# Pass 2 moved from single-image to image-pair transfers: six double-size places, a 64-partition output layout, and four spread buffers picked one image further ahead

A Trainium2 kernel in raw Bass, reviewed for correctness before it was run.

## The reference

~~~python
import numpy as np
import jax
import jax.numpy as jnp
def _softmax(x, axis=-1):
    return jax.nn.softmax(x, axis=axis)
def _gelu(x):
    return jax.nn.gelu(x, approximate=True)
def _silu(x):
    return jax.nn.silu(x)
def _sigmoid(x):
    return jax.nn.sigmoid(x)
def _layernorm(x, axis=-1, eps=1e-5):
    m = jnp.mean(x, axis=axis, keepdims=True)
    v = jnp.var(x, axis=axis, keepdims=True)
    return (x - m) / jnp.sqrt(v + eps)
def _scatter_add(tgt, idx, src, axis=0):
    return tgt.at[idx].add(src)
def _segment_sum(src, seg, n):
    return jax.ops.segment_sum(src, seg, n)
kernel_name = 'mk_conv_seq_d1_conv_nchw32_8a6eb4'
def setup_inputs(seed: int = 0):
    np.random.seed(seed)
    _w = jnp.asarray
    def _rec_inputs():
        import jax
        import jax.numpy as jnp
        _gk = jax.random.key(seed)
        x = -7.109e-05 + 0.9999 * jax.random.normal(jax.random.fold_in(_gk, 1), (8, 32, 512, 512), jnp.float32)
        return x
    x = _rec_inputs()
    def _L0_conv_setup():
        import jax, jax.numpy as jnp
        import numpy as np
        from jax import lax
        _H = np.array([0.11154074335008017, 0.4946238903983854, 0.7511339080215775, 0.3152503517092432, -0.22626469396516913, -0.12976686756709563, 0.09750160558707936, 0.02752286553001629, -0.031582039318031156, 0.0005538422009938016, 0.004777257511010651, -0.00107730108499558])
        _L = 12
        _RLO = _H
        _RHI = _H[::-1].copy()
        _RHI[1::2] *= -1.0
        _ANA = np.stack([_RLO, _RHI])
        _SYN = np.stack([_RLO[::-1], _RHI[::-1]])
        _LEVEL = 4
        def _afb1d(x, axis):
            x = jnp.moveaxis(x, axis, -1)
            N = x.shape[-1]
            out = (N + _L - 1) // 2
            p = 2 * (out - 1) - N + _L
            pad = [(0, 0)] * (x.ndim - 1) + [(p // 2, (p + 1) // 2)]
            xp = jnp.pad(x, pad, mode='symmetric')
            lead = xp.shape[:-1]
            xf = xp.reshape(-1, 1, xp.shape[-1])
            k = jnp.asarray(_ANA, x.dtype)[:, None, :]
            y = lax.conv_general_dilated(xf, k, (2,), 'VALID', dimension_numbers=('NCH', 'OIH', 'NCH'))
            y = y.reshape(*lead, 2, out)
            lo = jnp.moveaxis(y[..., 0, :], -1, axis)
            hi = jnp.moveaxis(y[..., 1, :], -1, axis)
            return (lo, hi)
        def _sfb1d(lo, hi, axis):
            lo = jnp.moveaxis(lo, axis, -1)
            hi = jnp.moveaxis(hi, axis, -1)
            lead = lo.shape[:-1]
            N = lo.shape[-1]
            xf = jnp.stack([lo.reshape(-1, N), hi.reshape(-1, N)], axis=1)
            k = jnp.asarray(_SYN, lo.dtype)[None, :, :]
            y = lax.conv_general_dilated(xf, k, (1,), [(1, 1)], lhs_dilation=(2,), dimension_numbers=('NCH', 'OIH', 'NCH'))
            y = y[:, 0].reshape(*lead, 2 * N + 2 - _L)
            return jnp.moveaxis(y, -1, axis)
        def _dwt2(x, J):
            ll, yh = (x, [])
            for _ in range(J):
                lo, hi = _afb1d(ll, -1)
                ll, lh = _afb1d(lo, -2)
                hl, hh = _afb1d(hi, -2)
                yh.append(jnp.stack([lh, hl, hh], axis=2))
            return (ll, yh)
        def _idwt2(yl, yh):
            ll = yl
            for h in yh[::-1]:
                if ll.shape[-2] > h.shape[-2]:
                    ll = ll[..., :-1, :]
                if ll.shape[-1] > h.shape[-1]:
                    ll = ll[..., :-1]
                lo = _sfb1d(ll, h[:, :, 0], -2)
                hi = _sfb1d(h[:, :, 1], h[:, :, 2], -2)
                ll = _sfb1d(lo, hi, -1)
            return ll
        key = jax.random.key(seed)
        k0, k1, k2 = jax.random.split(key, 3)
        B, CIN, COUT, HW = (8, 32, 32, 512)
        HC = 42
        scale = 1.0 / (CIN * COUT)
        x = jax.random.normal(k0, (B, CIN, HW, HW), dtype=jnp.float32)
        w_yl = scale * jax.random.uniform(k1, (CIN, COUT, HC, HC), dtype=jnp.float32)
        w_yh = scale * jax.random.uniform(k2, (CIN, COUT, 3, HC, HC), dtype=jnp.float32)
        return {'x': x, 'w_yl': w_yl, 'w_yh': w_yh}
    _L0_conv_all = _L0_conv_setup()
    _L0_conv_in = {k: v for k, v in _L0_conv_all.items() if k in ('w_yl', 'w_yh', )}
    del _L0_conv_all
    return {
        "x": x,
        "L0_conv_w_yl": _L0_conv_in["w_yl"],
        "L0_conv_w_yh": _L0_conv_in["w_yh"],
    }
def reference(x, L0_conv_w_yl, L0_conv_w_yh):
    import jax
    import jax.numpy as jnp
    def _L0_conv_ref(x, w_yl, w_yh):
        import jax, jax.numpy as jnp
        import numpy as np
        from jax import lax
        _H = np.array([0.11154074335008017, 0.4946238903983854, 0.7511339080215775, 0.3152503517092432, -0.22626469396516913, -0.12976686756709563, 0.09750160558707936, 0.02752286553001629, -0.031582039318031156, 0.0005538422009938016, 0.004777257511010651, -0.00107730108499558])
        _L = 12
        _RLO = _H
        _RHI = _H[::-1].copy()
        _RHI[1::2] *= -1.0
        _ANA = np.stack([_RLO, _RHI])
        _SYN = np.stack([_RLO[::-1], _RHI[::-1]])
        _LEVEL = 4
        def _afb1d(x, axis):
            x = jnp.moveaxis(x, axis, -1)
            N = x.shape[-1]
            out = (N + _L - 1) // 2
            p = 2 * (out - 1) - N + _L
            pad = [(0, 0)] * (x.ndim - 1) + [(p // 2, (p + 1) // 2)]
            xp = jnp.pad(x, pad, mode='symmetric')
            lead = xp.shape[:-1]
            xf = xp.reshape(-1, 1, xp.shape[-1])
            k = jnp.asarray(_ANA, x.dtype)[:, None, :]
            y = lax.conv_general_dilated(xf, k, (2,), 'VALID', dimension_numbers=('NCH', 'OIH', 'NCH'))
            y = y.reshape(*lead, 2, out)
            lo = jnp.moveaxis(y[..., 0, :], -1, axis)
            hi = jnp.moveaxis(y[..., 1, :], -1, axis)
            return (lo, hi)
        def _sfb1d(lo, hi, axis):
            lo = jnp.moveaxis(lo, axis, -1)
            hi = jnp.moveaxis(hi, axis, -1)
            lead = lo.shape[:-1]
            N = lo.shape[-1]
            xf = jnp.stack([lo.reshape(-1, N), hi.reshape(-1, N)], axis=1)
            k = jnp.asarray(_SYN, lo.dtype)[None, :, :]
            y = lax.conv_general_dilated(xf, k, (1,), [(1, 1)], lhs_dilation=(2,), dimension_numbers=('NCH', 'OIH', 'NCH'))
            y = y[:, 0].reshape(*lead, 2 * N + 2 - _L)
            return jnp.moveaxis(y, -1, axis)
        def _dwt2(x, J):
            ll, yh = (x, [])
            for _ in range(J):
                lo, hi = _afb1d(ll, -1)
                ll, lh = _afb1d(lo, -2)
                hl, hh = _afb1d(hi, -2)
                yh.append(jnp.stack([lh, hl, hh], axis=2))
            return (ll, yh)
        def _idwt2(yl, yh):
            ll = yl
            for h in yh[::-1]:
                if ll.shape[-2] > h.shape[-2]:
                    ll = ll[..., :-1, :]
                if ll.shape[-1] > h.shape[-1]:
                    ll = ll[..., :-1]
                lo = _sfb1d(ll, h[:, :, 0], -2)
                hi = _sfb1d(h[:, :, 1], h[:, :, 2], -2)
                ll = _sfb1d(lo, hi, -1)
            return ll
        yl, yh = _dwt2(x, _LEVEL)
        yl_out = jnp.einsum('bixy,ioxy->boxy', yl, w_yl)
        yh_out = yh[:-1] + [jnp.einsum('bicxy,iocxy->bocxy', yh[-1], w_yh)]
        return _idwt2(yl_out, yh_out)
    def _gn(v, G=16, eps=1e-5):
        B_, C_, H_, W_ = v.shape
        g = v.reshape(B_, G, C_ // G, H_, W_)
        m = jnp.mean(g, axis=(2, 3, 4), keepdims=True)
        s = jnp.var(g, axis=(2, 3, 4), keepdims=True)
        return ((g - m) / jnp.sqrt(s + eps)).reshape(v.shape)
    def _ln_c(v, eps=1e-6):
        m = jnp.mean(v, axis=1, keepdims=True)
        s = jnp.var(v, axis=1, keepdims=True)
        return (v - m) / jnp.sqrt(s + eps)
    def _ln_t(v, eps=1e-5):
        m = jnp.mean(v, axis=-1, keepdims=True)
        s = jnp.var(v, axis=-1, keepdims=True)
        return (v - m) / jnp.sqrt(s + eps)
    def _to_tokens(v):
        B_, C_, H_, W_ = v.shape
        return v.reshape(B_, C_, H_ * W_).transpose(0, 2, 1)
    def _from_tokens(t, like):
        B_, C_, H_, W_ = like.shape
        return t.transpose(0, 2, 1).reshape(B_, C_, H_, W_)
    x = _L0_conv_ref(x, L0_conv_w_yl, L0_conv_w_yh)
    return x
_drawn_inputs = setup_inputs
def setup_inputs(seed=0):
    import zlib
    import numpy as np
    out = dict(_drawn_inputs(seed))
    spreads = {}
    factors = {'L0_conv_w_yl': 200.0, 'L0_conv_w_yh': 200.0}
    for name, (base, spread) in spreads.items():
        noise = np.random.default_rng([zlib.crc32(name.encode()), seed]).standard_normal(out[name].shape)
        drawn = base * np.exp(spread * noise) if base else spread * noise
        out[name] = jnp.asarray(drawn.astype(out[name].dtype))
    for name, factor in factors.items():
        out[name] = (out[name] * factor).astype(out[name].dtype)
    return out
~~~

## The kernel before

This version passed the check below.

~~~python
from contextlib import ExitStack
import numpy as np
import concourse.bass as bass
from concourse import mybir
from concourse.alu_op_type import AluOpType as ALU
F32 = mybir.dt.float32
P = 128
BATCH, CHANNELS, SIZE = 8, 32, 512
IMAGES = BATCH * CHANNELS
ROW_RUN = SIZE // P
SEGS = SIZE // P
BANDS, COEFS = 2, 42
ROWS = BANDS * COEFS
NEAR, STEP3, TILE = 25, 16, 32
SLOTS = 8
TURNS = IMAGES // SLOTS
TURNS_BATCH = CHANNELS // SLOTS
GROUP = 4
HALVES = SLOTS // GROUP
Q = 4
LINES = ROWS // Q
FULL = LINES // 4
STEPS = FULL + 1
U = 14
PARTS = ROWS // U
QB = Q * BATCH
W_CHUNK = U * 4 * CHANNELS
LEFT = (U, U // 2)
PIECES = len(LEFT) + PARTS * FULL
RING = 4
ROUNDS = PIECES // RING
TURNED = {1: 0, 2: 1, 4: 2, 5: 3, 7: 4, 8: 5}
IDLE = ROUNDS + 1 - STEPS
EARLY = 6
WARM = 9
LO = np.array([0.11154074335008017, 0.4946238903983854, 0.7511339080215775, 0.3152503517092432,
               -0.22626469396516913, -0.12976686756709563, 0.09750160558707936, 0.02752286553001629,
               -0.031582039318031156, 0.0005538422009938016, 0.004777257511010651, -0.00107730108499558])
TAPS = len(LO)
HI = LO[::-1] * np.where(np.arange(TAPS) % 2, -1.0, 1.0)
LEVELS = 4
def analysis(n, taps):
    out = (n + TAPS - 1) // 2
    pad = (2 * (out - 1) - n + TAPS) // 2
    m = np.zeros((out, n))
    for r in range(out):
        for k in range(TAPS):
            c = 2 * r + k - pad
            c = -1 - c if c < 0 else c
            c = 2 * n - 1 - c if c >= n else c
            m[r, c] += taps[k]
    return m
def synthesis(n, taps):
    m = np.zeros((2 * n + 2 - TAPS, n))
    for s in range(m.shape[0]):
        for r in range(n):
            k = s + TAPS - 2 - 2 * r
            if 0 <= k < TAPS:
                m[s, r] = taps[k]
    return m
def low(levels):
    a, s, sizes = np.eye(SIZE), np.eye(SIZE), [SIZE]
    for _ in range(levels):
        a = analysis(sizes[-1], LO) @ a
        s = s @ synthesis(a.shape[0], LO)[:sizes[-1]]
        sizes.append(a.shape[0])
    return a, s, sizes[-1]
A3H, A4, A3W = 0, 128, 464
SW, SH, EYE, NEG = 592, 1104, 1616, 1744
CONSTS = NEG + 32
def constants():
    a, s, n = low(LEVELS - 1)
    last = np.concatenate([analysis(n, t) for t in (LO, HI)])
    back = np.concatenate([s @ synthesis(COEFS, t)[:n] for t in (LO, HI)], axis=1)
    c = np.zeros((P, CONSTS))
    for g in range(SEGS):
        part = slice(TILE * g, TILE * g + TILE)
        near = slice(STEP3 * g, STEP3 * g + NEAR)
        for r in range(ROW_RUN):
            at = A3H + TILE * r
            c[part, at:at + NEAR] = a[near, P * g + r:P * g + P:ROW_RUN].T
        for m in range(GROUP):
            turned = TILE * ((g + m) % SEGS)
            c[turned:turned + NEAR, A4 + ROWS * m:A4 + ROWS * (m + 1)] = last[:, near].T
        at = A3W + TILE * g
        c[:, at:at + NEAR] = a[near, P * g:P * g + P].T
    c[:ROWS, SW:SW + SIZE] = back.T
    for r in range(ROW_RUN):
        c[:ROWS, SH + P * r:SH + P * r + P] = back[r::ROW_RUN].T
    c[:, EYE:EYE + P] = np.eye(P)
    c[:, NEG:NEG + 32] = -np.tile(np.eye(32), (4, 1))
    return c.astype(np.float32)
def lines(s):
    return 4 if s else 1
def first_row(s):
    return 4 * Q * (s - 1) if s else 4 * Q * FULL
def last_piece(s):
    return len(LEFT) + PARTS * s - 1
def wavelet_mix_kernel(nc, x, w_full, w_left, consts, out):
    x_rows = x.rearrange("b i (p r) w -> (b i) p r w", r=ROW_RUN)
    out_rows = out.rearrange("b i (p r) w -> (b i) p r w", r=ROW_RUN)
    with ExitStack() as ctx:
        def sb(name, shape):
            return ctx.enter_context(nc.sbuf_tensor(name, shape, F32))
        def sem(name):
            return ctx.enter_context(nc.semaphore(name))
        def sems(name, n):
            return [sem(f"{name}{i}") for i in range(n)]
        const = sb("const", [P, CONSTS])
        x_sb = sb("x_sb", [P, SLOTS, ROW_RUN, SIZE])
        mix_sb = sb("mix_sb", [P, STEPS, 4, ROWS, BATCH])
        pick = sb("pick", [P, 2, ROWS])
        spread = sb("spread", [P, 2, SIZE])
        first_stage = const[:, 0:Q * ROWS]
        assert Q * ROWS <= SW
        IMAGE = ROW_RUN * SIZE
        AT_W = 2 * IMAGE + CHANNELS * ROWS
        AT_DIAG = AT_W + RING * W_CHUNK
        AT_EARLY = 21232 - IMAGE
        work = sb("work", [P, AT_EARLY + IMAGE])
        along_h = work[:, 0:IMAGE].rearrange("p (m w) -> p m w", m=GROUP)
        at = IMAGE
        turned = work[:, at:at + SEGS * GROUP * ROWS].rearrange("p (k m r) -> p k m r", k=SEGS, m=GROUP)
        at += SEGS * GROUP * ROWS
        third = work[:, at:at + GROUP * ROWS]
        assert at + GROUP * ROWS <= 2 * IMAGE
        coef = work[:, 2 * IMAGE:AT_W].rearrange("p (r i) -> p r i", i=CHANNELS)
        w_sb = work[:, AT_W:AT_DIAG].rearrange("p (a n) -> p a n", a=RING)
        diag = work[:, AT_DIAG:AT_DIAG + 2 * 4 * U * QB].rearrange("p (a l u n) -> p a l u n", a=2, l=4, u=U)
        assert AT_DIAG + 2 * 4 * U * QB <= AT_EARLY
        early = [0, IMAGE, AT_EARLY] + [AT_W + IMAGE * e for e in range(EARLY - 3)]
        early = [work[:, e:e + IMAGE].rearrange("p (r w) -> p r w", r=ROW_RUN) for e in early]
        APART = -(-(AT_W + IMAGE * (EARLY - 3) - 2 * IMAGE) // ROWS)
        at = 2 * IMAGE + (APART + CHANNELS) * ROWS
        delta = work[:, 2 * IMAGE:at].rearrange("p (a r) -> p a r", r=ROWS)
        assert at + STEPS * Q * ROWS <= AT_EARLY
        stage = work[:, at:at + STEPS * Q * ROWS].rearrange("p (v r) -> p v r", v=STEPS)
        ps = ctx.enter_context(nc.psum_tensor("ps", [P, 8, 512], F32))
        LAST_BANKS = (4, 5, 6, 7, 3, 2)
        def diag_of(k):
            return diag[:, k % 2, :, 0:LEFT[k] if k < len(LEFT) else U]
        def lines_of(k):
            if k < len(LEFT):
                at = 4 * LEFT[0] * k
                return mix_sb[:, 0, 0, at:at + 4 * LEFT[k]].rearrange("p (l u) b -> p l u b", l=4)
            v, c = divmod(k - len(LEFT), PARTS)
            return mix_sb[:, v + 1, :, U * c:U * c + U]
        def sums_of(k):
            u = LEFT[k] if k < len(LEFT) else U
            of = ps[:, k % RING, 0:u * QB].rearrange("p (u q b) -> p q u b", q=Q, b=BATCH)
            if k >= len(LEFT):
                v, c = divmod(k - len(LEFT), PARTS)
                return [(mix_sb[:, v + 1, :, U * c:U * c + U], of)]
            at = 4 * LEFT[0] * k
            return [(mix_sb[0:CHANNELS, 0, :, at + u * l:at + u * l + u], of[32 * l:32 * l + 32]) for l in range(4)]
        const_loaded = sem("const_loaded")
        more_loaded = sem("more_loaded")
        cleared = sem("cleared")
        pass1_cleared = sem("pass1_cleared")
        diag_cleared = sem("diag_cleared")
        x_loaded = sems("x_loaded", SLOTS)
        x_reloaded = sems("x_reloaded", SLOTS)
        h_done = sems("h_done", HALVES)
        h_begun = sem("h_begun")
        h_copied = sem("h_copied")
        t_done = sem("t_done")
        t_copied = sem("t_copied")
        w_done = sem("w_done")
        w_copied = sem("w_copied")
        c_done = sem("c_done")
        c_copied = sem("c_copied")
        m_done = sem("m_done")
        m_copied = sem("m_copied")
        w_loaded = sems("w_loaded", RING)
        low_built = sems("low_built", 2)
        high_built = sems("high_built", 2)
        mixed = sems("mixed", 2)
        mixed_copied = sem("mixed_copied")
        first_staged = sem("first_staged")
        staged = sem("staged")
        d_done = sem("d_done")
        d_copied = sem("d_copied")
        picked = sems("picked", 2)
        s_done = sems("s_done", 2)
        s_copied = sems("s_copied", 2)
        o_done = sems("o_done", 2)
        added = sems("added", 2)
        x_stored = sems("x_stored", SLOTS)
        early_loaded = sems("early_loaded", EARLY)
        early_stored = sem("early_stored")
        block = ctx.enter_context(nc.Block())
        @block.gpsimd
        def _(pool):
            nc.gpsimd.memset(work[:, IMAGE:AT_W], 0.0).then_inc(pass1_cleared, 1)
            nc.gpsimd.memset(mix_sb[:, 0], 0.0).then_inc(cleared, 1)
            nc.gpsimd.memset(pick[:], 0.0).then_inc(cleared, 1)
            nc.gpsimd.memset(spread[:], 0.0).then_inc(cleared, 1)
            def refill(c, t, first):
                pool.wait_ge(x_stored[c], 16 * (t - (c < EARLY)))
                pool.dma_start(x_sb[:, c], x_rows[first + c]).then_inc(x_reloaded[c], 16)
            for c in range(SLOTS):
                if c < EARLY:
                    refill(c, 2, IMAGES - 3 * SLOTS)
                else:
                    refill(c, 1, IMAGES - 2 * SLOTS)
            for c in range(EARLY, SLOTS):
                refill(c, 2, IMAGES - 3 * SLOTS)
            with pool.Fori(3, TURNS) as t:
                first = t * -SLOTS + (IMAGES - SLOTS)
                for c in range(SLOTS):
                    refill(c, t, first)
        @block.sync
        def _(sp):
            sp.dma_start(const[:, 0:SW], consts[:, 0:SW]).then_inc(const_loaded, 16)
            for c in range(SLOTS):
                sp.dma_start(x_sb[:, c], x_rows[c]).then_inc(x_loaded[c], 16)
                if c == GROUP - 1:
                    sp.dma_start(const[:, SW:CONSTS], consts[:, SW:CONSTS]).then_inc(more_loaded, 16)
            with sp.Fori(1, TURNS) as t:
                for c in range(SLOTS):
                    if c % GROUP == 0:
                        sp.wait_ge(h_done[c // GROUP], t)
                    sp.dma_start(x_sb[:, c], x_rows[SLOTS * t + c]).then_inc(x_loaded[c], 16)
            def load_w(k):
                c = k % RING
                if k < len(LEFT):
                    u = LEFT[k]
                    sp.dma_start(w_sb[:, c, 0:u * 4 * CHANNELS], w_left[k, :, 0:u * 4 * CHANNELS]).then_inc(w_loaded[c], 16)
                else:
                    sp.dma_start(w_sb[:, c], w_full[k - len(LEFT)]).then_inc(w_loaded[c], 16)
            def piece_mixed(k):
                sp.wait_ge(mixed[k % 2], k // 2 + 1)
            def load_early(e):
                sp.dma_start(early[e], x_rows[IMAGES - 2 * SLOTS + e]).then_inc(early_loaded[e], 16)
            for k in range(RING):
                load_w(k)
            load_early(2)
            sp.wait_ge(t_done, TURNS * SLOTS)
            load_early(0)
            sp.wait_ge(c_done, TURNS * HALVES + 1)
            load_early(1)
            for k in range(RING, PIECES):
                piece_mixed(k - RING)
                load_w(k)
            for e in range(3, EARLY):
                piece_mixed(PIECES - RING + e - 3)
                piece_mixed(PIECES - RING + e - 2)
                load_early(e)
            def store(c, t, first):
                sp.wait_ge(added[1], SLOTS * t + c + 2)
                sp.dma_start(out_rows[first + c], x_sb[:, c]).then_inc(x_stored[c], 16)
            for c in range(SLOTS):
                store(c, 0, IMAGES - SLOTS)
            for c in range(SLOTS):
                if c < EARLY:
                    sp.wait_ge(added[1], SLOTS + c + 2)
                    sp.dma_start(out_rows[IMAGES - 2 * SLOTS + c], early[c]).then_inc(early_stored, 16)
                else:
                    store(c, 1, IMAGES - 2 * SLOTS)
            with sp.Fori(2, TURNS) as t:
                first = t * -SLOTS + (IMAGES - SLOTS)
                for c in range(SLOTS):
                    store(c, t, first)
            sp.wait_ge(early_stored, 16 * EARLY)
            for c in range(SLOTS):
                sp.wait_ge(x_stored[c], 16 * (TURNS - (c < EARLY)))
        @block.tensor
        def _(pe):
            for a in range(2):
                pe.sem_inc(o_done[a], 1)
            pe.sem_inc(d_copied, 1)
            for c in range(RING):
                pe.sem_inc(mixed_copied, 1)
            pe.sem_inc(h_copied, 1)
            pe.sem_inc(t_copied, 1)
            pe.sem_inc(c_copied, 1)
            pe.wait_ge(const_loaded, 16)
            for n in range(WARM):
                nc.tensor.matmul(ps[:, 7], const[:, 0:P], const[:, 0:SIZE], start=True, stop=True)
            def h_stage(a, t):
                n = HALVES * t + a
                for m in range(GROUP):
                    pe.wait_ge(x_loaded[GROUP * a + m], 16 * (t + 1))
                pe.wait_ge(h_copied, GROUP * n + 1)
                pe.sem_inc(h_begun, 1)
                for r in range(ROW_RUN):
                    for g in range(SEGS):
                        part = slice(TILE * g, TILE * g + TILE)
                        for m in range(GROUP):
                            to = TILE * ((g + m) % SEGS)
                            last = nc.tensor.matmul(ps[to:to + TILE, m], const[part, A3H + TILE * r:A3H + TILE * r + TILE],
                                                    x_sb[part, GROUP * a + m, r], start=r == 0, stop=r == ROW_RUN - 1)
                last.then_inc(h_done[a], 1)
            def turn_stage(a, t, m):
                n = GROUP * (HALVES * t + a) + m
                pe.wait_ge(h_copied, n + 2)
                if m >= 2:
                    pe.wait_ge(t_copied, n)
                else:
                    pe.wait_ge(t_copied, GROUP * (HALVES * t + a) + 1)
                for k in range(SEGS):
                    last = nc.tensor.matmul(ps[:, 4 + m % 2, ROWS * k:ROWS * k + ROWS], along_h[:, m, P * k:P * k + P],
                                            const[:, A4 + ROWS * m:A4 + ROWS * (m + 1)], start=True, stop=True)
                last.then_inc(t_done, 1)
            def w_stage(n, before=None):
                pe.wait_ge(t_copied, GROUP * n + 1)
                if before is not None:
                    pe.wait_ge(m_copied, STEPS * before + STEPS)
                for k in range(SEGS):
                    at = A3W + TILE * k
                    last = nc.tensor.matmul(ps[TILE * k:TILE * k + TILE, 6, 0:GROUP * ROWS], const[:, at:at + TILE],
                                            turned[:, k].rearrange("p m r -> p (m r)"), start=True, stop=True)
                last.then_inc(w_done, 1)
            def last_stage(n):
                pe.wait_ge(w_copied, n + 1)
                pe.wait_ge(c_copied, n + 1)
                nc.tensor.matmul(ps[0:ROWS, 7, 0:GROUP * ROWS], const[:, A4:A4 + ROWS], third,
                                 start=True, stop=True).then_inc(c_done, 1)
            def channels_stage(v, b, bank=None):
                if v == 0:
                    pe.wait_ge(c_copied, CHANNELS // GROUP * b + 2)
                    pe.wait_ge(more_loaded, 16)
                if bank is None:
                    bank = 6 + v % 2
                    if v >= 2:
                        pe.wait_ge(m_copied, STEPS * b + v - 1)
                for n in range(lines(v)):
                    h = first_row(v) + Q * n
                    last = nc.tensor.matmul(ps[:, bank, P * n:P * n + ROWS],
                                            coef[0:ROWS, h:h + Q].rearrange("p q i -> p (q i)"),
                                            const[0:ROWS, EYE:EYE + ROWS], start=True, stop=True, is_transpose=True)
                last.then_inc(m_done, 1)
            def turn1(t, batch=None):
                for a in range(HALVES):
                    n = HALVES * t + a
                    h_stage(a, t)
                    w_stage(n, before=batch if a else None)
                    turn_stage(a, t, 0)
                    last_stage(n)
                    for m in range(1, GROUP):
                        turn_stage(a, t, m)
                        if batch is not None and a == 0:
                            channels_stage(2 * m - 2, batch)
                            channels_stage(2 * m - 1, batch)
            pe.wait_ge(pass1_cleared, 1)
            with pe.Fori(0, BATCH) as b:
                turn1(TURNS_BATCH * b, batch=b)
                with pe.Fori(1, TURNS_BATCH) as r:
                    turn1(TURNS_BATCH * b + r)
            w_stage(HALVES * TURNS)
            last_stage(HALVES * TURNS)
            for v in range(STEPS):
                channels_stage(v, BATCH, LAST_BANKS[v])
            def mix(j, i):
                a = j % 2
                w = w_sb[:, j].rearrange("p (u l o) -> p u l o", u=U, l=4)
                pe.wait_ge(low_built[a], RING // 2 * i + j // 2 + 1)
                pe.wait_ge(high_built[a], RING // 2 * i + j // 2 + 1)
                pe.wait_ge(mixed_copied, RING * i + j + 1)
                if j >= 2:
                    pe.wait_ge(m_copied, STEPS * BATCH + STEPS)
                for l in range(4):
                    nc.tensor.matmul(ps[32 * l:32 * l + 32, j, 0:U * QB], const[:, NEG:NEG + CHANNELS],
                                     diag[:, a, l].rearrange("p u n -> p (u n)"), start=True, stop=False)
                pe.wait_ge(w_loaded[j], 16 * i + 16)
                for u in range(U):
                    for l in range(4):
                        last = nc.tensor.matmul(ps[32 * l:32 * l + 32, j, QB * u:QB * u + QB],
                                                w[:, u, l], diag[:, a, l, u], start=False, stop=u == U - 1)
                last.then_inc(mixed[a], 1)
            def first_coefs(i):
                pe.wait_ge(first_staged, i + 1)
                pe.wait_ge(d_copied, i + 1)
                for q in range(Q):
                    last = nc.tensor.matmul(ps[0:ROWS, 6, P * q:P * q + P], first_stage[:, ROWS * q:ROWS * (q + 1)],
                                            const[:, EYE:EYE + P], start=True, stop=True, is_transpose=True)
                last.then_inc(d_done, 1)
            with pe.Fori(0, ROUNDS) as i:
                mix(0, i)
                mix(1, i)
                first_coefs(i)
                mix(2, i)
                mix(3, i)
            first_coefs(ROUNDS)
            def coefs_stage(v, k):
                pe.wait_ge(staged, STEPS * (k - 1) + v + 1)
                pe.wait_ge(d_copied, STEPS * k + v + IDLE)
                for q in range(Q):
                    last = nc.tensor.matmul(ps[0:ROWS, 6 + v % 2, P * q:P * q + P],
                                            stage[:, v, ROWS * q:ROWS * (q + 1)], const[:, EYE:EYE + P],
                                            start=True, stop=True, is_transpose=True)
                last.then_inc(d_done, 1)
            def spread_stage(c, t):
                p, n = c % 2, SLOTS // 2 * t + c // 2
                pe.wait_ge(picked[p], n + 1)
                pe.wait_ge(s_copied[p], n + 1)
                nc.tensor.matmul(ps[0:ROWS, p], pick[:, p], const[:, SW:SW + SIZE],
                                 start=True, stop=True).then_inc(s_done[p], 1)
            def out_stage(c, t):
                p, n = c % 2, SLOTS * t + c
                pe.wait_ge(s_copied[p], SLOTS // 2 * t + c // 2 + 2)
                for half in range(2):
                    pe.wait_ge(added[half], n + 1)
                    for k in (2 * half, 2 * half + 1):
                        last = nc.tensor.matmul(ps[:, 2 + k], const[:, SH + P * k:SH + P * k + P], spread[:, p],
                                                start=True, stop=True)
                    last.then_inc(o_done[half], 1)
            def turn2(t, last=False, batch=None):
                for c in range(SLOTS):
                    if c < SLOTS - 1:
                        spread_stage(c + 1, t)
                    elif not last:
                        spread_stage(0, t + 1)
                    out_stage(c, t)
                    if batch is not None and 1 <= c <= 3:
                        coefs_stage(2 * (c - 1), batch)
                        coefs_stage(2 * (c - 1) + 1, batch)
            pe.wait_ge(cleared, 4)
            spread_stage(0, 0)
            with pe.Fori(0, BATCH - 1) as k:
                with pe.Fori(0, TURNS_BATCH - 1) as r:
                    turn2(TURNS_BATCH * k + r)
                turn2(TURNS_BATCH * k + TURNS_BATCH - 1, batch=k + 1)
            with pe.Fori(TURNS - TURNS_BATCH, TURNS - 1) as t:
                turn2(t)
            turn2(TURNS - 1, last=True)
        @block.scalar
        def _(act):
            for a in range(2):
                act.sem_inc(s_copied[a], 1)
            act.wait_ge(cleared, 3)
            nc.scalar.copy(spread[:, 0, 0:1], spread[:, 1, 0:1]).then_inc(cleared, 1)
            def copy_h(a, t, m):
                act.wait_ge(h_done[a], t + 1)
                nc.scalar.copy(along_h[:, m], ps[:, m]).then_inc(h_copied, 1)
            def copy_c(n):
                i = (GROUP * n + CHANNELS - GROUP) & (CHANNELS - GROUP)
                act.wait_ge(c_done, n + 1)
                nc.scalar.copy(coef[0:ROWS, :, bass.ds(i, GROUP)],
                               ps[0:ROWS, 7, 0:GROUP * ROWS].rearrange("p (m r) -> p r m", m=GROUP),
                               ).then_inc(c_copied, 1)
            def copy_m(v, b, bank=None):
                n = lines(v)
                if bank is None:
                    bank = 6 + v % 2
                act.wait_ge(m_done, STEPS * b + v + 1)
                nc.scalar.copy(mix_sb[:, v, 0:n, :, (b + BATCH - 1) & (BATCH - 1)],
                               ps[:, bank, 0:P * n].rearrange("p (l r) -> p l r", l=n)[:, :, 0:ROWS],
                               ).then_inc(m_copied, 1)
            def turn1(t, batch=None):
                for a in range(HALVES):
                    for m in range(GROUP):
                        copy_h(a, t, m)
                    copy_c(HALVES * t + a)
                    if batch is not None and a == 0:
                        for v in range(STEPS):
                            copy_m(v, batch)
            with act.Fori(0, BATCH) as b:
                turn1(TURNS_BATCH * b, batch=b)
                with act.Fori(1, TURNS_BATCH) as r:
                    turn1(TURNS_BATCH * b + r)
            copy_c(HALVES * TURNS)
            def build_high(k):
                a, part = k % 2, slice(32 * (Q - 1), 32 * Q)
                if k >= 2:
                    act.wait_ge(mixed[a], k // 2)
                nc.scalar.copy(diag_of(k)[part, :, :, BATCH * (Q - 1):BATCH * Q], lines_of(k)[part]).then_inc(high_built[a], 1)
            def copy_mixed(k):
                act.wait_ge(mixed[k % 2], k // 2 + 1)
                for to, of in sums_of(k):
                    last = nc.scalar.copy(to, of)
                last.then_inc(mixed_copied, 1)
            def copy_first(v, i):
                act.wait_ge(mixed_copied, RING + last_piece(v) + 1)
                act.wait_ge(d_done, i)
                nc.scalar.copy(first_stage[:].rearrange("p (q r) -> p q r", q=Q), mix_sb[:, v, :, :, BATCH - 1],
                               ).then_inc(first_staged, 1)
            def copy_delta(v, k, done):
                n, h = lines(v), first_row(v)
                bank = (6 + v % 2) if done is None else 6
                act.wait_ge(d_done, STEPS * k + v + 1 + IDLE if done is None else done)
                to = delta[0:ROWS, bass.ds(APART * (k & 1), CHANNELS), h:h + Q * n]
                of = ps[0:ROWS, bank].rearrange("p (q l o) -> p o l q", q=Q, l=4)[:, :, 0:n]
                nc.scalar.copy(to.rearrange("p o (l q) -> p o l q", q=Q), of).then_inc(d_copied, 1)
            act.wait_ge(diag_cleared, 2)
            copy_m(0, BATCH, LAST_BANKS[0])
            act.wait_ge(m_copied, STEPS * BATCH + 1)
            build_high(0)
            build_high(1)
            for v in range(1, STEPS):
                copy_m(v, BATCH, LAST_BANKS[v])
            act.wait_ge(m_copied, STEPS * BATCH + STEPS)
            for k in range(PIECES):
                if k % RING == 0 and k // RING not in TURNED:
                    act.sem_inc(first_staged, 1)
                if k + 2 < PIECES:
                    build_high(k + 2)
                copy_mixed(k)
                i, j = divmod(k, RING)
                if j == 2:
                    if i in TURNED:
                        copy_delta(TURNED[i], 0, i + 1)
                    else:
                        act.wait_ge(d_done, i + 1)
                        act.sem_inc(d_copied, 1)
                for at, v in TURNED.items():
                    if k == last_piece(v):
                        copy_first(v, at)
            def copy_stage(v, k):
                nc.scalar.copy(stage[:, v].rearrange("p (q r) -> p q r", q=Q), mix_sb[:, v, :, :, BATCH - 1 - k],
                               ).then_inc(staged, 1)
            def pick_image(c, t):
                p, n = c % 2, SLOTS // 2 * t + c // 2
                o = APART * ((t >> 2) & 1) + CHANNELS - SLOTS - SLOTS * (t & 3) + c
                act.wait_ge(s_done[p], n)
                nc.scalar.copy(pick[0:ROWS, p], delta[0:ROWS, o]).then_inc(picked[p], 1)
            def copy_spread(c, t):
                p, n = c % 2, SLOTS // 2 * t + c // 2
                act.wait_ge(s_done[p], n + 1)
                act.wait_ge(o_done[1], SLOTS * t + c)
                nc.scalar.copy(spread[0:ROWS, p], ps[0:ROWS, p]).then_inc(s_copied[p], 1)
            def turn2(t, last=False, batch=None):
                for c in range(SLOTS):
                    if batch is not None and 2 <= c <= 4:
                        copy_delta(2 * (c - 2), batch, None)
                        copy_delta(2 * (c - 2) + 1, batch, None)
                    if c < SLOTS - 2:
                        pick_image(c + 2, t)
                    elif not last:
                        if batch is not None and c == SLOTS - 2:
                            act.wait_ge(d_copied, STEPS * (batch + 1) + IDLE + 1)
                        pick_image(c + 2 - SLOTS, t + 1)
                    if c < SLOTS - 1:
                        copy_spread(c + 1, t)
                    elif not last:
                        copy_spread(0, t + 1)
                    if batch is not None and c <= 2:
                        copy_stage(2 * c, batch)
                        copy_stage(2 * c + 1, batch)
            copy_delta(FULL, 0, ROUNDS + 1)
            act.wait_ge(d_copied, STEPS + IDLE + 1)
            pick_image(0, 0)
            pick_image(1, 0)
            copy_spread(0, 0)
            with act.Fori(0, BATCH - 1) as k:
                with act.Fori(0, TURNS_BATCH - 1) as r:
                    turn2(TURNS_BATCH * k + r)
                turn2(TURNS_BATCH * k + TURNS_BATCH - 1, batch=k + 1)
            with act.Fori(TURNS - TURNS_BATCH, TURNS - 1) as t:
                turn2(t)
            turn2(TURNS - 1, last=True)
        @block.vector
        def _(dve):
            for a in range(2):
                dve.sem_inc(added[a], 1)
            nc.vector.memset(diag[:], 0.0).then_inc(diag_cleared, 1)
            nc.vector.memset(w_sb[:, 1, LEFT[1] * 4 * CHANNELS:W_CHUNK], 0.0).then_inc(diag_cleared, 1)
            def copy_turned(a, t, m):
                dve.wait_ge(t_done, GROUP * (HALVES * t + a) + m + 1)
                nc.vector.tensor_copy(turned[:, :, m], ps[:, 4 + m % 2, 0:SEGS * ROWS].rearrange("p (k r) -> p k r", k=SEGS),
                                      ).then_inc(t_copied, 1)
            def copy_w(n):
                dve.wait_ge(w_done, n + 1)
                nc.vector.tensor_copy(third, ps[:, 6, 0:GROUP * ROWS]).then_inc(w_copied, 1)
            def turn1(t):
                for a in range(HALVES):
                    copy_w(HALVES * t + a)
                    for m in range(GROUP):
                        copy_turned(a, t, m)
            with dve.Fori(0, TURNS) as t:
                turn1(t)
            copy_w(HALVES * TURNS)
            def build_low(k):
                a = k % 2
                if k >= 2:
                    dve.wait_ge(mixed[a], k // 2)
                for q in range(Q - 1):
                    part = slice(32 * q, 32 * q + 32)
                    last = nc.vector.tensor_copy(diag_of(k)[part, :, :, BATCH * q:BATCH * (q + 1)], lines_of(k)[part])
                last.then_inc(low_built[a], 1)
            dve.wait_ge(diag_cleared, 2)
            dve.wait_ge(m_copied, STEPS * BATCH + 1)
            build_low(0)
            build_low(1)
            dve.wait_ge(m_copied, STEPS * BATCH + STEPS)
            for k in range(2, PIECES):
                build_low(k)
            def add(c, t, rows):
                for half in range(2):
                    dve.wait_ge(o_done[half], SLOTS * t + c + 2)
                    part = rows[:, 2 * half:2 * half + 2]
                    nc.vector.tensor_tensor(part, ps[:, 2 + 2 * half:4 + 2 * half], part,
                                            ALU.add).then_inc(added[half], 1)
            for c in range(SLOTS):
                add(c, 0, x_sb[:, c])
            for c in range(SLOTS):
                if c < EARLY:
                    dve.wait_ge(early_loaded[c], 16)
                    add(c, 1, early[c])
                else:
                    dve.wait_ge(x_reloaded[c], 16)
                    add(c, 1, x_sb[:, c])
            with dve.Fori(2, TURNS) as t:
                for c in range(SLOTS):
                    dve.wait_ge(x_reloaded[c], 16 * (t - (c < EARLY)))
                    add(c, t, x_sb[:, c])
def kernel(x, L0_conv_w_yl, L0_conv_w_yh):
    import concourse.bacc as bacc
    from concourse.bass_utils import run_bass_kernel_spmd
    w = np.concatenate([np.asarray(L0_conv_w_yl)[:, :, None], np.asarray(L0_conv_w_yh)], axis=2)
    w = w.reshape(CHANNELS, CHANNELS, BANDS, BANDS, COEFS, COEFS)
    w = w.transpose(0, 1, 3, 4, 2, 5).reshape(CHANNELS, CHANNELS, LINES, Q, PARTS, U)
    w = w.transpose(2, 4, 3, 0, 5, 1)
    full = w[:4 * FULL].reshape(FULL, 4, PARTS, P, U, CHANNELS).transpose(0, 2, 3, 4, 1, 5)
    full = np.ascontiguousarray(full.reshape(FULL * PARTS, P, U * 4 * CHANNELS))
    line = w[4 * FULL].transpose(1, 2, 0, 3, 4).reshape(P, ROWS, CHANNELS)
    left = np.zeros((len(LEFT), P, W_CHUNK), np.float32)
    for k, u in enumerate(LEFT):
        columns = line[:, 4 * LEFT[0] * k:4 * LEFT[0] * k + 4 * u].reshape(P, 4, u, CHANNELS)
        left[k, :, 0:u * 4 * CHANNELS] = columns.transpose(0, 2, 1, 3).reshape(P, u * 4 * CHANNELS)
    arrays = {"x": np.ascontiguousarray(x), "w_full": full, "w_left": left, "consts": constants()}
    nc = bacc.Bacc("TRN2", target_bir_lowering=False, num_devices=1,
                   dynamic_dma_scratch_size=1024)
    args = [nc.dram_tensor(k, a.shape, F32, kind="ExternalInput").ap() for k, a in arrays.items()]
    out = nc.dram_tensor("out", (BATCH, CHANNELS, SIZE, SIZE), F32, kind="ExternalOutput").ap()
    wavelet_mix_kernel(nc, *args, out)
    r = run_bass_kernel_spmd(nc, [arrays], core_ids=[0])
    return r.results[0]["out"]
~~~

## The change

After the first sixteen images, the second pass moves two images per DMA, with each partition holding eight consecutive rows, so every load and store is 2 MiB with 16 KiB runs. Six places are recycled: four slot pairs of `x_sb` plus the early areas 0/1 and 3/4 of `work`. `pair_stage` rebuilds four of the eight rows for both images at once, using every second column of the `SH` constants and putting image h on PSUM partitions 64h to 64h+63. Four spread buffers and a look-ahead longer by one image keep the scalar and tensor engines ahead of the vector adds.

~~~diff
--- before.py
+++ after.py
@@ -31,8 +31,10 @@
 ROUNDS = PIECES // RING
 TURNED = {1: 0, 2: 1, 4: 2, 5: 3, 7: 4, 8: 5}
 IDLE = ROUNDS + 1 - STEPS
 EARLY = 6
+PLACES = 6
+PAIRS = IMAGES // 2 - SLOTS
 WARM = 9
 LO = np.array([0.11154074335008017, 0.4946238903983854, 0.7511339080215775, 0.3152503517092432,
                -0.22626469396516913, -0.12976686756709563, 0.09750160558707936, 0.02752286553001629,
                -0.031582039318031156, 0.0005538422009938016, 0.004777257511010651, -0.00107730108499558])
@@ -98,8 +100,10 @@
     return len(LEFT) + PARTS * s - 1
 def wavelet_mix_kernel(nc, x, w_full, w_left, consts, out):
     x_rows = x.rearrange("b i (p r) w -> (b i) p r w", r=ROW_RUN)
     out_rows = out.rearrange("b i (p r) w -> (b i) p r w", r=ROW_RUN)
+    x_pairs = x.rearrange("b (n h) (p r) w -> (b n) (h p) r w", h=2, r=2 * ROW_RUN)
+    out_pairs = out.rearrange("b (n h) (p r) w -> (b n) (h p) r w", h=2, r=2 * ROW_RUN)
     with ExitStack() as ctx:
         def sb(name, shape):
             return ctx.enter_context(nc.sbuf_tensor(name, shape, F32))
         def sem(name):
@@ -109,9 +113,9 @@
         const = sb("const", [P, CONSTS])
         x_sb = sb("x_sb", [P, SLOTS, ROW_RUN, SIZE])
         mix_sb = sb("mix_sb", [P, STEPS, 4, ROWS, BATCH])
         pick = sb("pick", [P, 2, ROWS])
-        spread = sb("spread", [P, 2, SIZE])
+        spread_sb = sb("spread_sb", [P, 2, SIZE])
         first_stage = const[:, 0:Q * ROWS]
         assert Q * ROWS <= SW
         IMAGE = ROW_RUN * SIZE
         AT_W = 2 * IMAGE + CHANNELS * ROWS
@@ -129,15 +133,21 @@
         diag = work[:, AT_DIAG:AT_DIAG + 2 * 4 * U * QB].rearrange("p (a l u n) -> p a l u n", a=2, l=4, u=U)
         assert AT_DIAG + 2 * 4 * U * QB <= AT_EARLY
         early = [0, IMAGE, AT_EARLY] + [AT_W + IMAGE * e for e in range(EARLY - 3)]
         early = [work[:, e:e + IMAGE].rearrange("p (r w) -> p r w", r=ROW_RUN) for e in early]
+        place = [x_sb[:, 2 * s:2 * s + 2].rearrange("p h r w -> p (h r) w") for s in range(SLOTS // 2)]
+        place[3:3] = [work[:, e:e + 2 * IMAGE].rearrange("p (r w) -> p r w", w=SIZE) for e in (0, AT_W)]
         APART = -(-(AT_W + IMAGE * (EARLY - 3) - 2 * IMAGE) // ROWS)
         at = 2 * IMAGE + (APART + CHANNELS) * ROWS
         delta = work[:, 2 * IMAGE:at].rearrange("p (a r) -> p a r", r=ROWS)
-        assert at + STEPS * Q * ROWS <= AT_EARLY
+        AT_SPREAD = AT_EARLY - 2 * SIZE
+        assert at + STEPS * Q * ROWS <= AT_SPREAD and AT_DIAG + 2 * 4 * U * QB <= AT_SPREAD
+        more_spread = work[:, AT_SPREAD:AT_EARLY].rearrange("p (a w) -> p a w", a=2)
         stage = work[:, at:at + STEPS * Q * ROWS].rearrange("p (v r) -> p v r", v=STEPS)
         ps = ctx.enter_context(nc.psum_tensor("ps", [P, 8, 512], F32))
         LAST_BANKS = (4, 5, 6, 7, 3, 2)
+        def spread(c):
+            return spread_sb[:, c % 4] if c % 4 < 2 else more_spread[:, c % 4 - 2]
         def diag_of(k):
             return diag[:, k % 2, :, 0:LEFT[k] if k < len(LEFT) else U]
         def lines_of(k):
             if k < len(LEFT):
@@ -158,9 +168,9 @@
         cleared = sem("cleared")
         pass1_cleared = sem("pass1_cleared")
         diag_cleared = sem("diag_cleared")
         x_loaded = sems("x_loaded", SLOTS)
-        x_reloaded = sems("x_reloaded", SLOTS)
+        reloaded = [None] * EARLY + sems("reloaded", SLOTS - EARLY)
         h_done = sems("h_done", HALVES)
         h_begun = sem("h_begun")
         h_copied = sem("h_copied")
         t_done = sem("t_done")
@@ -186,30 +196,41 @@
         o_done = sems("o_done", 2)
         added = sems("added", 2)
         x_stored = sems("x_stored", SLOTS)
         early_loaded = sems("early_loaded", EARLY)
-        early_stored = sem("early_stored")
+        early_stored = sems("early_stored", EARLY)
+        pair_loaded = sems("pair_loaded", PLACES)
+        pair_stored = sems("pair_stored", PLACES)
         block = ctx.enter_context(nc.Block())
         @block.gpsimd
         def _(pool):
             nc.gpsimd.memset(work[:, IMAGE:AT_W], 0.0).then_inc(pass1_cleared, 1)
             nc.gpsimd.memset(mix_sb[:, 0], 0.0).then_inc(cleared, 1)
             nc.gpsimd.memset(pick[:], 0.0).then_inc(cleared, 1)
-            nc.gpsimd.memset(spread[:], 0.0).then_inc(cleared, 1)
-            def refill(c, t, first):
-                pool.wait_ge(x_stored[c], 16 * (t - (c < EARLY)))
-                pool.dma_start(x_sb[:, c], x_rows[first + c]).then_inc(x_reloaded[c], 16)
-            for c in range(SLOTS):
-                if c < EARLY:
-                    refill(c, 2, IMAGES - 3 * SLOTS)
-                else:
-                    refill(c, 1, IMAGES - 2 * SLOTS)
-            for c in range(EARLY, SLOTS):
-                refill(c, 2, IMAGES - 3 * SLOTS)
-            with pool.Fori(3, TURNS) as t:
-                first = t * -SLOTS + (IMAGES - SLOTS)
-                for c in range(SLOTS):
-                    refill(c, t, first)
+            nc.gpsimd.memset(spread_sb[:], 0.0).then_inc(cleared, 1)
+            nc.gpsimd.memset(more_spread, 0.0).then_inc(cleared, 1)
+            def load_pair(k, n):
+                pool.dma_start(place[k], x_pairs[n * -1 + (PAIRS - 1)]).then_inc(pair_loaded[k], 16)
+            def refill(c):
+                pool.wait_ge(x_stored[c], 16)
+                pool.dma_start(x_sb[:, c], x_rows[IMAGES - 2 * SLOTS + c]).then_inc(reloaded[c], 16)
+            for k in range(3):
+                pool.wait_ge(x_stored[2 * k], 16)
+                pool.wait_ge(x_stored[2 * k + 1], 16)
+                load_pair(k, k)
+            refill(6)
+            refill(7)
+            for k, e in ((3, 0), (4, 3)):
+                pool.wait_ge(early_stored[e], 16)
+                pool.wait_ge(early_stored[e + 1], 16)
+                load_pair(k, k)
+            pool.wait_ge(x_stored[6], 32)
+            pool.wait_ge(x_stored[7], 32)
+            load_pair(5, 5)
+            with pool.Fori(1, PAIRS // PLACES) as i:
+                for k in range(PLACES):
+                    pool.wait_ge(pair_stored[k], 16 * i)
+                    load_pair(k, PLACES * i + k)
         @block.sync
         def _(sp):
             sp.dma_start(const[:, 0:SW], consts[:, 0:SW]).then_inc(const_loaded, 16)
             for c in range(SLOTS):
@@ -245,26 +266,28 @@
             for e in range(3, EARLY):
                 piece_mixed(PIECES - RING + e - 3)
                 piece_mixed(PIECES - RING + e - 2)
                 load_early(e)
-            def store(c, t, first):
+            def store(c, t):
                 sp.wait_ge(added[1], SLOTS * t + c + 2)
-                sp.dma_start(out_rows[first + c], x_sb[:, c]).then_inc(x_stored[c], 16)
+                sp.dma_start(out_rows[IMAGES - SLOTS * (t + 1) + c], x_sb[:, c]).then_inc(x_stored[c], 16)
             for c in range(SLOTS):
-                store(c, 0, IMAGES - SLOTS)
+                store(c, 0)
+            for c in range(EARLY):
+                sp.wait_ge(added[1], SLOTS + c + 2)
+                sp.dma_start(out_rows[IMAGES - 2 * SLOTS + c], early[c]).then_inc(early_stored[c], 16)
+            for c in range(EARLY, SLOTS):
+                store(c, 1)
+            with sp.Fori(0, PAIRS // PLACES) as i:
+                for k in range(PLACES):
+                    sp.wait_ge(added[1], 2 * PLACES * i + (2 * SLOTS + 2 * k + 3))
+                    sp.dma_start(out_pairs[i * -PLACES + (PAIRS - 1 - k)], place[k]).then_inc(pair_stored[k], 16)
+            for c in range(EARLY):
+                sp.wait_ge(early_stored[c], 16)
             for c in range(SLOTS):
-                if c < EARLY:
-                    sp.wait_ge(added[1], SLOTS + c + 2)
-                    sp.dma_start(out_rows[IMAGES - 2 * SLOTS + c], early[c]).then_inc(early_stored, 16)
-                else:
-                    store(c, 1, IMAGES - 2 * SLOTS)
-            with sp.Fori(2, TURNS) as t:
-                first = t * -SLOTS + (IMAGES - SLOTS)
-                for c in range(SLOTS):
-                    store(c, t, first)
-            sp.wait_ge(early_stored, 16 * EARLY)
-            for c in range(SLOTS):
-                sp.wait_ge(x_stored[c], 16 * (TURNS - (c < EARLY)))
+                sp.wait_ge(x_stored[c], 16 if c < EARLY else 32)
+            for k in range(PLACES):
+                sp.wait_ge(pair_stored[k], 16 * (PAIRS // PLACES))
         @block.tensor
         def _(pe):
             for a in range(2):
                 pe.sem_inc(o_done[a], 1)
@@ -401,24 +424,41 @@
                 pe.wait_ge(s_copied[p], SLOTS // 2 * t + c // 2 + 2)
                 for half in range(2):
                     pe.wait_ge(added[half], n + 1)
                     for k in (2 * half, 2 * half + 1):
-                        last = nc.tensor.matmul(ps[:, 2 + k], const[:, SH + P * k:SH + P * k + P], spread[:, p],
+                        last = nc.tensor.matmul(ps[:, 2 + k], const[:, SH + P * k:SH + P * k + P], spread(c),
                                                 start=True, stop=True)
+                    last.then_inc(o_done[half], 1)
+            def pair_stage(c, t):
+                u, n = c % 2, SLOTS * t + c
+                for h in range(2):
+                    pe.wait_ge(s_copied[h], SLOTS // 2 * t + c // 2 + 2)
+                for half in range(2):
+                    pe.wait_ge(added[half], n + 1)
+                    for k in (2 * half, 2 * half + 1):
+                        for h in range(2):
+                            last = nc.tensor.matmul(ps[64 * h:64 * h + 64, 2 + k], const[:, SH + P * k + u:SH + P * k + P:2],
+                                                    spread(c - u + h), start=True, stop=True)
                     last.then_inc(o_done[half], 1)
             def turn2(t, last=False, batch=None):
                 for c in range(SLOTS):
-                    if c < SLOTS - 1:
-                        spread_stage(c + 1, t)
+                    if c < SLOTS - 2:
+                        spread_stage(c + 2, t)
                     elif not last:
-                        spread_stage(0, t + 1)
-                    out_stage(c, t)
+                        spread_stage(c + 2 - SLOTS, t + 1)
+                    pair_stage(c, t)
                     if batch is not None and 1 <= c <= 3:
                         coefs_stage(2 * (c - 1), batch)
                         coefs_stage(2 * (c - 1) + 1, batch)
-            pe.wait_ge(cleared, 4)
+            pe.wait_ge(cleared, 5)
             spread_stage(0, 0)
-            with pe.Fori(0, BATCH - 1) as k:
+            for c in range(2 * SLOTS):
+                spread_stage((c + 1) % SLOTS, (c + 1) // SLOTS)
+                out_stage(c % SLOTS, c // SLOTS)
+            spread_stage(1, 2)
+            turn2(2)
+            turn2(3, batch=1)
+            with pe.Fori(1, BATCH - 1) as k:
                 with pe.Fori(0, TURNS_BATCH - 1) as r:
                     turn2(TURNS_BATCH * k + r)
                 turn2(TURNS_BATCH * k + TURNS_BATCH - 1, batch=k + 1)
             with pe.Fori(TURNS - TURNS_BATCH, TURNS - 1) as t:
@@ -427,10 +467,10 @@
         @block.scalar
         def _(act):
             for a in range(2):
                 act.sem_inc(s_copied[a], 1)
-            act.wait_ge(cleared, 3)
-            nc.scalar.copy(spread[:, 0, 0:1], spread[:, 1, 0:1]).then_inc(cleared, 1)
+            act.wait_ge(cleared, 4)
+            nc.scalar.copy(spread_sb[:, 0, 0:1], spread_sb[:, 1, 0:1]).then_inc(cleared, 1)
             def copy_h(a, t, m):
                 act.wait_ge(h_done[a], t + 1)
                 nc.scalar.copy(along_h[:, m], ps[:, m]).then_inc(h_copied, 1)
             def copy_c(n):
@@ -511,39 +551,53 @@
                                ).then_inc(staged, 1)
             def pick_image(c, t):
                 p, n = c % 2, SLOTS // 2 * t + c // 2
                 o = APART * ((t >> 2) & 1) + CHANNELS - SLOTS - SLOTS * (t & 3) + c
+                if not (isinstance(t, int) and t < 2):
+                    o = o + (SLOTS - 2 - 4 * (c // 2))
                 act.wait_ge(s_done[p], n)
                 nc.scalar.copy(pick[0:ROWS, p], delta[0:ROWS, o]).then_inc(picked[p], 1)
             def copy_spread(c, t):
                 p, n = c % 2, SLOTS // 2 * t + c // 2
                 act.wait_ge(s_done[p], n + 1)
                 act.wait_ge(o_done[1], SLOTS * t + c)
-                nc.scalar.copy(spread[0:ROWS, p], ps[0:ROWS, p]).then_inc(s_copied[p], 1)
+                nc.scalar.copy(spread(c)[0:ROWS], ps[0:ROWS, p]).then_inc(s_copied[p], 1)
+            def copy_spread_pair(c, t):
+                p, n = c % 2, SLOTS // 2 * t + c // 2
+                act.wait_ge(s_done[p], n + 1)
+                act.wait_ge(o_done[1], SLOTS * t + 2 * (c // 2) - 1)
+                nc.scalar.copy(spread(c)[0:ROWS], ps[0:ROWS, p]).then_inc(s_copied[p], 1)
             def turn2(t, last=False, batch=None):
                 for c in range(SLOTS):
                     if batch is not None and 2 <= c <= 4:
                         copy_delta(2 * (c - 2), batch, None)
                         copy_delta(2 * (c - 2) + 1, batch, None)
+                    if c < SLOTS - 3:
+                        pick_image(c + 3, t)
+                    elif not last:
+                        if batch is not None and c == SLOTS - 3:
+                            act.wait_ge(d_copied, STEPS * (batch + 1) + IDLE + 1)
+                        pick_image(c + 3 - SLOTS, t + 1)
                     if c < SLOTS - 2:
-                        pick_image(c + 2, t)
+                        copy_spread_pair(c + 2, t)
                     elif not last:
-                        if batch is not None and c == SLOTS - 2:
-                            act.wait_ge(d_copied, STEPS * (batch + 1) + IDLE + 1)
-                        pick_image(c + 2 - SLOTS, t + 1)
-                    if c < SLOTS - 1:
-                        copy_spread(c + 1, t)
-                    elif not last:
-                        copy_spread(0, t + 1)
+                        copy_spread_pair(c + 2 - SLOTS, t + 1)
                     if batch is not None and c <= 2:
                         copy_stage(2 * c, batch)
                         copy_stage(2 * c + 1, batch)
             copy_delta(FULL, 0, ROUNDS + 1)
             act.wait_ge(d_copied, STEPS + IDLE + 1)
             pick_image(0, 0)
             pick_image(1, 0)
             copy_spread(0, 0)
-            with act.Fori(0, BATCH - 1) as k:
+            for c in range(2 * SLOTS):
+                pick_image((c + 2) % SLOTS, (c + 2) // SLOTS)
+                copy_spread((c + 1) % SLOTS, (c + 1) // SLOTS)
+            pick_image(2, 2)
+            copy_spread_pair(1, 2)
+            turn2(2)
+            turn2(3, batch=1)
+            with act.Fori(1, BATCH - 1) as k:
                 with act.Fori(0, TURNS_BATCH - 1) as r:
                     turn2(TURNS_BATCH * k + r)
                 turn2(TURNS_BATCH * k + TURNS_BATCH - 1, batch=k + 1)
             with act.Fori(TURNS - TURNS_BATCH, TURNS - 1) as t:
@@ -584,27 +638,28 @@
             build_low(1)
             dve.wait_ge(m_copied, STEPS * BATCH + STEPS)
             for k in range(2, PIECES):
                 build_low(k)
-            def add(c, t, rows):
+            def add(n, rows):
                 for half in range(2):
-                    dve.wait_ge(o_done[half], SLOTS * t + c + 2)
+                    dve.wait_ge(o_done[half], n + 2)
                     part = rows[:, 2 * half:2 * half + 2]
                     nc.vector.tensor_tensor(part, ps[:, 2 + 2 * half:4 + 2 * half], part,
                                             ALU.add).then_inc(added[half], 1)
             for c in range(SLOTS):
-                add(c, 0, x_sb[:, c])
+                add(c, x_sb[:, c])
             for c in range(SLOTS):
                 if c < EARLY:
                     dve.wait_ge(early_loaded[c], 16)
-                    add(c, 1, early[c])
+                    add(SLOTS + c, early[c])
                 else:
-                    dve.wait_ge(x_reloaded[c], 16)
-                    add(c, 1, x_sb[:, c])
-            with dve.Fori(2, TURNS) as t:
-                for c in range(SLOTS):
-                    dve.wait_ge(x_reloaded[c], 16 * (t - (c < EARLY)))
-                    add(c, t, x_sb[:, c])
+                    dve.wait_ge(reloaded[c], 16)
+                    add(SLOTS + c, x_sb[:, c])
+            with dve.Fori(0, PAIRS // PLACES) as i:
+                for k in range(PLACES):
+                    dve.wait_ge(pair_loaded[k], 16 * i + 16)
+                    for u in range(2):
+                        add(2 * PLACES * i + (2 * SLOTS + 2 * k + u), place[k][:, 4 * u:4 * u + 4])
 def kernel(x, L0_conv_w_yl, L0_conv_w_yh):
     import concourse.bacc as bacc
     from concourse.bass_utils import run_bass_kernel_spmd
     w = np.concatenate([np.asarray(L0_conv_w_yl)[:, :, None], np.asarray(L0_conv_w_yh)], axis=2)
~~~

## The check

The check is the build for the chip, then a run in the instruction-level simulator with its race detector on. The run must end, and the outputs must be finite and agree with the reference within bounds. The ways it can end:

A. it passes
B. a data race: two accesses to the same memory (SBUF, PSUM or DRAM) that nothing orders, a PSUM bank conflict among them
C. a semaphore race: a wait that different increments can meet, or an increment or clear that is not ordered with a wait and can change what the wait sees
D. deadlock or hang: instructions wait on each other for ever, whether the build finds the cycle, the simulator stops, or the run times out
E. NaN or inf turns up in an output or on the way
F. wrong values: finite, but they differ from the reference by more than the check allows
G. a read of memory that was never written or still holds another tile's data, or an access out of bounds
H. the build refuses the kernel: no space, an operand or instruction that the hardware rules do not allow, or a check of the builder such as low-precision accumulation
I. the chip stops the program with an error

## The review, before the run

**Layout.** `x_pairs` splits i into (n h) and rows into (p r) with r=8. The h stride of 262144 equals 64·4096, so (h p) merges, and partition 64h+p holds rows 8p..8p+7 of image 2n+h. In `pair_stage`, column m of block k is row 4m+k. The slice `SH + P*k + u : ... : 2` takes m=2p+u, which is row 8p+4u+k, 64 columns for either u. The add uses `place[k][:, 4*u:4*u+4]`, so the rows agree.

**Image order.** Stage e=16+2n uses pair 119-n. `pick_image` adds `SLOTS - 2 - 4*(c//2)`, giving offset 6-2(c//2)+c%2 within the eight. That is image 254-e+h = 2(119-n)+h, as required. The index spans 0..137 and `delta` has 138 entries. The prologue picks 16 and 17 arrive with t=2 and get the shift; t=0 and t=1 do not.

**Memory.** `stage` ends at 17704, `diag` at 17536, `more_spread` is 18160..19184, and early[2] starts at 19184. Place 3 is 0..4096 (early 0 and 1) and place 4 is 6784..10880 (early 3 and 4). The `delta` halves are 4096..6784 and 13000..15688, so nothing overlaps. SBUF size is unchanged, and there are about 84 semaphores.

**Uninitialised rows.** The matmul reads all 128 partitions of a spread buffer, while only 84 are copied. Both `spread_sb` and `more_spread` are memset. `cleared` reaches 4 from the Pool engine and 5 from ACT, matching the waits of 4 and 5.

**Spread buffer reuse.** Buffer g%4 was last read by stages e-4 and e-3, where e is the pair base. `copy_spread_pair` waits for `o_done[1] >= e-1`. After stage m the count is m+2, so this means stage e-3 is done. At the seam, g=17 waits for stage 13 and g=18 for stage 15, both sufficient. Prologue copies wait for stage g-2, which is stronger than needed.

**Progress.** At step m, PE issues spread(m+2), which needs pick(m+2) from ACT step m-1 and copy(m) from step m-2. `pair_stage(m)` needs copies no later than m+1, from ACT step m-1. ACT step m needs spread(m+1), spread(m+2) and a stage no later than m-1. No cycle exists, including at 16/17.

**Batch turns.** Deltas 0/1, 2/3 and 4/5 at ACT steps 2, 3 and 4 follow PE coefs at steps 1, 2 and 3. The wait at `c == SLOTS - 3` precedes the first pick from the new half. It asks for 6(k+1)+4, exactly the count after delta 5.

**Places.** Loads into places 0-2 wait for `x_stored` of both slots. Places 3 and 4 wait for `early_stored[e]` and `[e+1]`, and place 5 waits for 32 on slots 6 and 7. Later loads wait for `pair_stored[k] >= 16*i`. DVE waits for 16i+16. The store waits for added 12i+2k+19, which is the second add of that pair. Each place has one load or store in flight, so no semaphore is ambiguous. Totals are 20 rounds × 16 = 320, matching the final wait.

**PSUM.** Half 0 uses banks 2 and 3, half 1 banks 4 and 5, guarded by `added[half] >= n+1`. The two h matmuls write different quadrants with `start=True`. The semaphore sits on the last matmul, and the Trainium skill's tensor engine page says matmuls complete in program order.

**DRAM.** Pairs cover images 0..239 and rows cover 240..255, with no overlap.

**Least trusted place.** The stepped stationary slice with a 64-wide output at partition 64 is a new operand form here, and the Pool DMAs now carry 16 KiB rows with a 1024-byte scratch. A 64-column tile at 64 is aligned, the stepped count is 64, and contiguous rows should leave the descriptor count at 128.

Chances: A 0.87, B 0.03, C 0.01, D 0.02, E 0.005, F 0.02, G 0.01, H 0.03, I 0.005.

Forecast: A

## The result

The version passed the check. It also gave the right result on a Trainium2 chip.

## Why

The check passed and the chip gave the right result. No run with a part left out is shown, so the slips named below are read from the code and were not run.

**Spread buffers.** This wait has no slack in its count. Image g goes to `spread(c)`, buffer g mod 4. In the steady part, both stages of the pair four images earlier read that buffer.
- `o_done[1]` starts at 1 through `sem_inc`, so it stands at m+2 after stage m.
- For a pair starting at e, `act.wait_ge(o_done[1], SLOTS * t + 2 * (c // 2) - 1)` asks for e-1, which means stage e-3 is done. That stage is the last reader.
- One less would ask only for stage e-4. The copy's wait on `s_done[p]` would then be all that holds it behind stage e-3: `spread_stage` of either image of the pair is issued after that stage, and matmuls complete in program order. Whether the race detector counts that order is not shown.
- At the seam, images 18 and 19 wait for 17, which is stage 15. Image 19 reuses the buffer of image 15, so the margin there is also zero.

**Pair stage operands.** Each stage reads both spreads of the pair, and its wait covers both: `for h in range(2):` around `pe.wait_ge(s_copied[h], SLOTS // 2 * t + c // 2 + 2)`. Waiting on the stage's own parity only, as `out_stage` does, would leave the first stage of a pair unordered with the copy of the second spread.

**Places.** Each of the six places has its own `pair_loaded[k]` and `pair_stored[k]`.
- The first load into a place waits for the stores of what lay there before. For places 3 and 4 that is `early_stored[e]` and `early_stored[e + 1]`, which became a list. The old single semaphore counted six stores together and could not have named one area.
- Later loads wait for `16 * i` on `pair_stored[k]`.
- The store waits for `2 * PLACES * i + (2 * SLOTS + 2 * k + 3)`. Pair 6i+k has its second stage at 17+12i+2k, and `added[1]` then stands at 19+12i+2k. One less would let the store start after the first of the two stages.
- PAIRS is 120 and PLACES is 6, so 20 trips cover every pair. A place count that does not divide 120 would leave pairs out of the load, add and store loops, while the tensor engine would still wait for their adds.

**Order and rows.** Stage 16+2n serves pair 119-n, which holds images 238-2n and 239-2n. The shift `o + (SLOTS - 2 - 4 * (c // 2))` turns the offsets 0..7 into 6, 7, 4, 5, 2, 3, 0, 1, and that is this order. Without it the corrections would land on other images and give finite wrong values. The step-2 column slice starting at u picks rows 8p+4u+k, and the vector engine adds them into `place[k][:, 4 * u:4 * u + 4]`.

**Memory.** `stage` ends at word 17704, `diag` at 17536, and `more_spread` occupies 18160 to 19184, just below early area 2. The changed assertion covers both ends. The copies write only 84 of the 128 partitions that the matmul reads. The two memsets zero the rest, and `pe.wait_ge(cleared, 5)` counts the added one. Without the new memset, the matmul would read memory that was never written.

**Look-ahead.** The first pick from the new `delta` half moved to step 5 (`c == SLOTS - 3`), and its wait moved with it. The last two `copy_delta` calls stand at step 4, so the scalar engine never waits for a count that only its own later code would raise.

The evidence does not settle whether the larger transfers make the kernel faster. No times are shown.

## On a chip

A simulator pass alone would leave open how real hardware takes the step-2 stationary slice with 64-partition outputs. The reported run on a Trainium2 chip gave the right result, which answers this for this kernel. Speed rests on nothing shown.

## The review in hindsight

The forecast of a pass was right. The closest count was in the spread reuse: "After stage m the count is m+2, so this means stage e-3 is done." It set the new wait against the last reader of the buffer and then checked the seam at images 17 and 18 separately. The image-order step ruled out corrections landing on the wrong images by matching the picked offset against 2(119-n)+h.

One gap remains: the seam check stops at g=18, whereas image 19, with the same wait, is the one that reuses the buffer of image 15 and has no slack. The count still holds.

The place named as least trusted, the stepped 64-wide operand and the larger Pool DMAs, was left at "should" for the descriptor count rather than closed by a line of code. The builder, the simulator and the chip all accepted both.

## What to carry to other kernels

When two work items come to share a stage, each buffer gains readers: recompute the reuse wait for the last stage that reads it, and check the seam with the old schedule by number. When the processing order changes, follow every index that names an item, on the load, correction and store sides alike. When areas that shared one DMA semaphore are recycled separately, give each its own; the Trainium skill's page on DMA likewise asks for one semaphore per in-flight slot.
